# A change to a kernel

A Trainium2 kernel in raw Bass. Each change is traced through the code before it is run; then its result is given, and at the end why.

## The inputs

From the reference program:

~~~python
kernel_name = 'mk_gnn_preln_d4_gnn_r8_bb3ce4'
~~~

The reference program's inputs, by name, type and shape:

~~~text
x: float32 [6250, 64]
src: int32 [206250]
dst: int32 [206250]
edge_type_8: int32 [206250]
edge_weight: float32 [206250]
L0_gnn_W: float32 [64, 64]
L0_gnn_att_src: float32 [4, 16]
L0_gnn_att_dst: float32 [4, 16]
L0_gnn_bias: float32 [64]
L0_gnn_gamma: float32 [64]
L0_gnn_beta: float32 [64]
L1_gnn_weight: float32 [64, 64]
L1_gnn_bias: float32 [64]
L2_gnn_W: float32 [64, 64]
L2_gnn_b: float32 [64]
L3_gnn_basis1: float32 [4, 64, 64]
L3_gnn_comp1: float32 [8, 4]
L3_gnn_root1: float32 [64, 64]
L3_gnn_bias1: float32 [64]
L3_gnn_basis2: float32 [4, 64, 64]
L3_gnn_comp2: float32 [8, 4]
L3_gnn_root2: float32 [64, 64]
L3_gnn_bias2: float32 [64]
~~~

## The kernel

This version passes the check below. Parts that the changes do not touch are left out, as marked.

~~~python
import concourse.bass as bass
from concourse import mybir
from contextlib import ExitStack
NODES = 6250
EDGES = 206250
DIM = 64
HEADS = 4
CH = DIM // HEADS
RELS = 8
BASES = 4
SLOPE = 0.2
EPS = 1e-5
P = 128
WINDOWS = -(-NODES // P)
# ... lines 15 to 17 left out
LASTW = WINDOWS - 1
# ... lines 19 to 31 left out
CPW = WINDOWS + 1
COLV = WINDOWS + 2
GS = (10, 8, 8, 8, 8, 8)
G0 = (0, 10, 18, 26, 34, 42)
NG = len(GS)
assert sum(GS) == CPW
# ... lines 38 to 48 left out
def is_zero(dx):
    return isinstance(dx, int) and dx == 0
def gnn_stack(nc, x, src, dst, etype, eweight, w0, att_src, att_dst, bias0, gamma0, beta0, w1t, b1, w2t, b2,
              basis1, comp1, root1, bias1, basis2, comp2, root2, bias2, out):
    f32, i32, bf16 = mybir.dt.float32, mybir.dt.int32, mybir.dt.bfloat16
    ALU, ACT, AX = mybir.AluOpType, mybir.ActivationFunctionType, mybir.AxisListType
# ... lines 55 to 60 stand in the diff
        def sb(name, shape, dt=f32):
            return ctx.enter_context(nc.sbuf_tensor(name, shape, dt))
        def sem(name):
            return ctx.enter_context(nc.semaphore(name))
        X = sb("X", [P, WINDOWS, DIM])
# ... lines 66 to 69 left out
        Hp = sb("Hp", [P, WINDOWS, TW], bf16)
# ... lines 71 to 78 left out
        csA = sb("csA", [P, WINDOWS * CPW], bf16)
        cdtA = sb("cdtA", [P, WINDOWS * CPW], bf16)
        cdA = sb("cdA", [P, WINDOWS * CPW], bf16)
        ewB = sb("ewB", [P, WINDOWS * CPW])
        csA3, cdtA3, cdA3 = (v[:, :].rearrange("p (w c) -> p w c", w=WINDOWS) for v in (csA, cdtA, cdA))
        typS = Y[:, :, :].rearrange("p w c -> p (w c)")[:, 0:WINDOWS * CPW // 2].bitcast(bf16)
# ... lines 85 to 100 left out
        pidx = sb("pidx", [P, 6])
# ... lines 102 to 125 left out
        class Carve:
            def __init__(self, at=0):
                self.at = at
            def take(self, n, dt=f32):
                size = n * (2 if dt is bf16 else 4)
                size = -(-size // 32) * 32
                a = self.at
                self.at += size
                assert self.at <= ARENA, self.at
                v = arena[:, a // 4:(a + size) // 4]
                if dt is not f32:
                    v = v.bitcast(dt)
                return v[:, 0:n]
# ... lines 139 to 151 left out
        cv = Carve()
# ... lines 153 to 155 left out
        rec_at = cv.at
        rec = cv.take(ECOLS * REC, bf16)
        rec3 = rec.rearrange("p (j f) -> p j f", f=REC)
        raw_at = cv.at
        E = cv.take(NJ * (EW + 3), bf16).rearrange("p (j c) -> p j c", j=NJ)
        cv.at = max(cv.at, raw_at + 3 * 6464)
        small_at = cv.at
# ... lines 163 to 165 left out
        keym, rank, rk, w2c, isd, gd, t37, r2, colv, slot, oe, oscan, zero37, u37 = (cv.take(NJ) for _ in range(14))
# ... lines 167 to 171 left out
        cdS = cv.take(3 * CPW, bf16).rearrange("p (t c) -> p t c", t=3)
        cb = cv.take(CPW, bf16)
        tcode = cv.take(2 * P, bf16)
        rc = Carve(raw_at)
        srcI, dstI, typI = (rc.take(COLS, i32) for _ in range(3))
# ... lines 177 to 183 left out
        fs, fe, fz = (rc.take(4 * WINDOWS)[0:32].rearrange("p (t w) -> p t w", t=4) for _ in range(3))
        f1, f2, f3, f4 = (rc.take(WINDOWS)[0:32] for _ in range(4))
        cnt_junk = rc.take(WINDOWS * CPW, bf16)
        cv = Carve()
        BC = [cv.take(2 * GS[0] * P, bf16) for _ in range(3)]
        OT = [cv.take(2 * GS[0] * P, bf16) for _ in range(3)]
        OD = [cv.take(GS[0] * P, bf16).rearrange("p (k n) -> p k n", n=P) for _ in range(3)]
        W3W = PARTS * (DIM + HEADS)
        W3 = [cv.take(GS[0] * W3W, bf16).rearrange("p (k c) -> p k c", c=W3W) for _ in range(2)]
        WV = DIM + HEADS
        Wf = [cv.take(GS[0] * WV).rearrange("p (k c) -> p k c", c=WV) for _ in range(2)]
        Rf = [cv.take(GS[0] * WV).rearrange("p (k c) -> p k c", c=WV) for _ in range(2)]
        mx = [cv.take(GS[0] * HEADS).rearrange("p (k c) -> p k c", c=HEADS) for _ in range(2)]
        cdw = cv.take(CPW)
# ... lines 198 to 203 left out
        cv = Carve()
        CD = [cv.take(GS[0] * P, bf16).rearrange("p (k n) -> p k n", n=P) for _ in range(3)]
        CS = [cv.take(GS[0] * P, bf16).rearrange("p (k n) -> p k n", n=P) for _ in range(3)]
        AB = [cv.take(GS[0] * P, bf16) for _ in range(3)]
        ccs, ccd = cv.take(CPW), cv.take(CPW)
        c_OM = cv.take(MC * P, bf16).rearrange("p (m n) -> p m n", m=MC)
        c_part = cv.take(WIDE)
        c_Gm = cv.take(MC * DIM).rearrange("p (m c) -> p m c", m=MC)
        c_Rm = cv.take(MC * DIM).rearrange("p (m c) -> p m c", m=MC)
# ... lines 213 to 219 stand in the diff
        RG = [cv.take(GS[0] * RW, bf16).rearrange("p (k c) -> p k c", c=RW) for _ in range(2)]
        r_cdw = cv.take(CPW)
        r_OM = cv.take(MC * 2 * P, bf16).rearrange("p (m n) -> p m n", m=MC)
        r_Gm = cv.take(MC * DIM).rearrange("p (m c) -> p m c", m=MC)
# ... lines 224 to 229 left out
        cv = Carve(2 * HTN)
        qsrc, qdst, qtyp, qew, qrel = (cv.take(COLS) for _ in range(5))
# ... lines 232 to 240 left out
        late_at = cv.at
# ... lines 242 to 248 left out
        qI = [rc.take(COLS, i32) for _ in range(2)]
        s_load, s_edges, s_x, s_xtail = sem("s_load"), sem("s_edges"), sem("s_x"), sem("s_xtail")
        s_dstrow = sem("s_dstrow")
        s_wts, s_wts3, s_wr = sem("s_wts"), sem("s_wts3"), sem("s_wr")
        s_const, s_pool, s_dve = sem("s_const"), sem("s_pool"), sem("s_dve")
        s_var, s_std, s_centered, s_squared = sem("s_var"), sem("s_std"), sem("s_centered"), sem("s_squared")
        s_h, s_h1, s_hrest, s_h2, s_hparts = sem("s_h"), sem("s_h1"), sem("s_hrest"), sem("s_h2"), sem("s_hparts")
        s_w, s_hT, s_hTc, s_y, s_yc = sem("s_w"), sem("s_hT"), sem("s_hTc"), sem("s_y"), sem("s_yc")
        s_stat, s_statT, s_statD, s_statA, s_runs = (sem(n) for n in (
            "s_stat", "s_statT", "s_statD", "s_statA", "s_runs"))
        s_c0, s_c0T, s_keys = sem("s_c0"), sem("s_c0T"), sem("s_keys")
        s_self, s_pself, s_t0, s_th = sem("s_self"), sem("s_pself"), sem("s_t0"), sem("s_th")
        s_held, s_table, s_begin, s_out = sem("s_held"), sem("s_table"), sem("s_begin"), sem("s_out")
        k_step, k_cum, k_pref, k_rank, k_free = (sem(n) for n in ("k_step", "k_cum", "k_pref", "k_rank", "k_free"))
        k_pool, k_ov, k_ovp, k_oe, k_slot = (sem(n) for n in ("k_pool", "k_ov", "k_ovp", "k_oe", "k_slot"))
        k_exp, k_perm, k_code, k_ew, k_cd = (sem(n) for n in ("k_exp", "k_perm", "k_code", "k_ew", "k_cd"))
# ... lines 265 to 277 stand in the diff
        q_gath = [[sem(f"q{n}_gath{s}") for s in range(STOP)] for n in range(6)]
        q_zp, q_zt, q_zc, q_zo = sem("q_zp"), sem("q_zt"), sem("q_zc"), sem("q_zo")
        KINDS = ("attention", "count", "weight", "relation", "relation")
        NN = WINDOWS * NG
# ... lines 282 to 290 left out
        def _(sp):
            sp.dma_start(X[:, 0:LASTW, :],
                         x[0:LASTW * P, :].rearrange("(w p) c -> p w c", p=P)).then_inc(s_x, 16)
            sp.wait_ge(s_xtail, 1)
            sp.dma_start(X[0:TAIL, LASTW, :], x[LASTW * P:NODES, :]).then_inc(s_x, 16)
            sp.dma_start(dstB_i, dst[0:1, :].to_broadcast((P, COLS))).then_inc(s_dstrow, 16)
            sp.dma_start(dstI, dst).then_inc(s_edges, 16)
            sp.dma_start(srcI, src).then_inc(s_edges, 16)
            sp.dma_start(typI, etype).then_inc(s_edges, 16)
            sp.dma_start(ewraw, eweight).then_inc(s_edges, 16)
            for n, v in enumerate((bias0, gamma0, beta0, b1, b2, bias1, bias2)):
                sp.dma_start(rows[:, n, :], v.rearrange("(a c) -> a c", a=1).to_broadcast((P, DIM))).then_inc(s_wts3, 16)
            for n, (b, c, rt) in enumerate(((basis1, comp1, root1), (basis2, comp2, root2))):
                for half in (slice(0, DIM), slice(DIM, P)):
                    sp.dma_start(basis[half, n, :, :], b.rearrange("b i o -> i b o")).then_inc(s_wts3, 16)
                    sp.dma_start(Wr[half, n, RELS, :], rt).then_inc(s_wts3, 16)
                sp.dma_start(comp[:, n, :, :].rearrange("p r b -> p (r b)"),
                             c.rearrange("r b -> (r b)").rearrange("(a c) -> a c", a=1)
                             .to_broadcast((P, RELS * BASES))).then_inc(s_wts3, 16)
            with sp.Fori(0, WINDOWS) as d:
                sp.wait_ge(k_tcode, d + 2)
                sp.dma_start(codes[bass.ds(d, 1)].rearrange("o t c n -> c (o t) n"),
                             tcode[0:CPW, :].rearrange("c (t n) -> c t n", t=2)).then_inc(k_tdma, 16)
            sp.wait_ge(s_t0, 1)
            sp.dma_start(t0.rearrange("(w p) c -> p w c", p=P), Y[:, :, :]).then_inc(s_table, 16)
            sp.wait_ge(s_runs, 1)
            runs = sp.value_load(runs_i[0:1, 0:1], min_val=1, max_val=2)
            sp.wait_ge(k_tdma, 16 * (WINDOWS + 1))
            with sp.If(runs > 1):
                for to, of in ((qrel.bitcast(i32), src), (qI[0], dst), (qI[1], etype), (qew, eweight)):
# ... lines 321 to 347 stand in the diff
            sp.dma_start(out[LASTW * P:NODES, :], X[0:TAIL, LASTW, :]).then_inc(s_load, 16)
            sp.wait_ge(s_load, 32)
            sp.wait_ge(s_table, 16 * 6)
        @block.gpsimd
        def _(pool):
# ... lines 353 to 365 left out
            made = 0
            for n in range(2):
                for b in range(BASES):
                    of_base = basis[:, n, b, :][:, None, :].to_broadcast((P, RELS, DIM))
                    of_relation = comp[:, n, :, b][:, :, None].to_broadcast((P, RELS, DIM))
# ... lines 371 to 373 left out
                    made += 1
                    pool.wait_ge(s_wr, made)
                    if b > 0:
                        pool.tensor_tensor(total, total, term, ALU.add).then_inc(s_wr, 1)
                        made += 1
                        pool.wait_ge(s_wr, made)
            PA, PC = 24, 3
            at = [None, 0]
            def plink(ins, hold=False):
                at[1] += 1
                ins.then_inc(k_pool, 1)
                pool.wait_ge(k_pool, at[0] + at[1])
                if hold:
                    pool.sem_inc(s_held, 1)
            def places(dx, first):
                at[0], at[1] = (0 if first else dx * (PA + PC) - PC), 0
                c = pool.value_load(c0i[0:1, bass.ds(dx, 1)], min_val=0, max_val=COLS - 1)
                plink(pool.tensor_tensor(w2c, w2[:, bass.ds(c, NJ)], pbase[:, 0:1].to_broadcast((P, NJ)), ALU.add))
                plink(pool.tensor_copy(tgc, tg32[:, bass.ds(c, NJ)]), True)
                plink(pool.tensor_scalar(isd, w2c, pbase[:, 1:2], None, ALU.is_equal))
# ... lines 394 to 420 left out
                plink(pool.tensor_scalar(u37, colv, -1.0, float(CPW), ALU.mult, ALU.add))
# ... lines 422 to 424 left out
                assert at[1] == PA
            def untyped_codes(dx, base):
                at[0], at[1] = base, 0
# ... lines 428 to 433 left out
                assert at[1] == PC
            pool.wait_ge(s_keys, 1)
            places(0, True)
            with pool.Fori(1, WINDOWS) as d:
# ... lines 438 to 442 left out
            def gather_all(n, table, width, by, tables, both=False):
                pool.wait_ge(s_table, 16 * tables)
                with pool.Fori(0, WINDOWS) as w:
                    with pool.Fori(0, COLS // STOP) as i:
                        for s in range(STOP):
# ... lines 448 to 452 left out
                            if both:
# ... lines 454 to 468 left out
            def split_few(of, rest, to, v, hi, mid, lo):
                mlink(pool.tensor_copy(to[:, :, hi:hi + v], of))
                mlink(pool.tensor_tensor(rest, of, to[:, :, hi:hi + v], ALU.subtract))
# ... lines 472 to 474 left out
            def lowest(order, dx, g, v):
                n = dx * NG + g
                sz = GS[g]
                pool.wait_ge(f_mid, order * NN + n + 1)
                pool.tensor_tensor(W3[g % 2][:, 0:sz, 2 * v:3 * v], Rf[g % 2][:, 0:sz, 0:v],
                                   W3[g % 2][:, 0:sz, v:2 * v], ALU.subtract).then_inc(f_low, 1)
            def few_bc(a, n):
                return a[:, :, None].to_broadcast((P, MC, n))
            pool.wait_ge(s_table, 16 * 2)
            pool.wait_ge(s_begin, 1)
            with pool.If(runs > 1):
                gather_all(1, t0, WIDE, 0, 2, True)
            with pool.Else():
# ... lines 488 to 490 left out
                for g in range(NG):
# ... lines 492 to 496 left out
                    if g == 4:
                        pool.wait_ge(f_mexp, 1)
                        for h in range(HEADS):
                            mlink(pool.tensor_tensor(
                                Wm[:, :, h * CH:(h + 1) * CH], Gm[:, :, h * CH:(h + 1) * CH],
                                Wm[:, :, DIM + h:DIM + h + 1].to_broadcast((P, MC, CH)), ALU.mult))
                        split_few(Wm, Gm[:, :, 0:WV], W3m, WV, 0, WV, 2 * WV)
                with pool.Fori(1, WINDOWS) as d:
# ... lines 505 to 507 left out
            pool.wait_ge(s_begin, 2)
# ... lines 509 to 516 left out
            pool.wait_ge(s_begin, 3)
# ... lines 518 to 531 left out
            for n in (3, 4):
                pool.wait_ge(s_table, 16 * (n + 2))
                pool.wait_ge(s_begin, n + 1)
# ... lines 535 to 545 left out
        def _(act):
            for n, v in enumerate((att_src, att_dst)):
                act.dma_start(att[:, n, :], v.rearrange("h c -> (h c)").rearrange("(a c) -> a c", a=1)
                              .to_broadcast((P, DIM))).then_inc(s_wts, 16)
# ... lines 550 to 600 left out
            def evict_turned(dx):
                act.wait_ge(k_tr, dx + 2)
                act.wait_ge(k_tdma, dx * 16 + 16)
                act.activation(tcode[0:CPW, :], psb[5][0:CPW, 0:2 * P], ACT.Copy).then_inc(k_tcode, 1)
# ... lines 605 to 624 left out
            def highest(order, dx, g, v):
                n = dx * NG + g
                act.wait_ge(f_whole, 2 * order * NN + n + 3)
                act.wait_ge(f_scat, 2 * order * NN + n + 2)
                act.activation(W3[g % 2][:, 0:GS[g], 0:v], Wf[g % 2][:, 0:GS[g], 0:v], ACT.Copy).then_inc(f_high, 1)
            def middle(order, dx, g, v):
                n = dx * NG + g
                act.wait_ge(f_rest, order * NN + n + 1)
# ... lines 633 to 638 left out
            act.wait_ge(s_begin, 1)
# ... lines 640 to 664 left out
            act.wait_ge(s_begin, 2)
            with act.If(runs < 2):
                with act.Fori(0, WINDOWS) as d:
                    for g in range(NG):
                        n = d * NG + g
                        act.wait_ge(f_gath, n + NN + 4)
                        act.wait_ge(f_scat, n + NN + 1)
# ... lines 672 to 679 left out
            act.wait_ge(s_begin, 3)
# ... lines 681 to 689 left out
            for n in (3, 4):
                o = n - 3
                act.wait_ge(s_begin, n + 1)
                with act.If(runs < 2):
                    def gathered(dx, g):
                        for i in range(GS[g] // 2):
                            q = G0[g] // 2 + i
                            act.wait_ge(r_gath, dx * (CPW // 2) + (o * WINDOWS * (CPW // 2) + q + 1))
                            if i == 0:
                                act.wait_ge(r_scat, dx * NG + (o * NN + g + 1))
                            act.activation(RG[g % 2][:, 2 * i:2 * i + 2, :].rearrange("p k c -> p (k c)"),
                                           ps[q % 2][:, 0:2 * RW], ACT.Copy).then_inc(r_ev, 1)
# ... lines 702 to 713 left out
                    def relate(dx, first, last):
                        for g in range(NG):
                            if g < NG - 1:
                                gathered(dx, g + 1)
                            elif not last:
                                gathered(dx + 1, 0)
                            if not first:
# ... lines 721 to 731 left out
                    with act.Fori(1, LASTW) as d:
# ... lines 733 to 741 left out
        def _(pe):
            def turn(n):
                width = (WIDE, DIM, DIM)[n]
                hT = hT_first if n == 0 else hT_later
                def flips(c):
                    v = n * CHUNKS + c
                    pe.wait_ge(s_hparts, 4 * n + (1 if c < 4 else 2))
# ... lines 749 to 780 left out
            def prefix(dx, j, first):
                pe.wait_ge(k_cum, dx * NJ + j + 1)
                here, i = ring_before(j, 4)
                if here or not first:
# ... lines 785 to 792 left out
            def permute(dx, j):
                pe.wait_ge(k_exp, dx * NJ + j + 1 + NJ)
                if j == 0 and not is_zero(dx):
# ... lines 796 to 802 left out
            def turn_codes(dx):
# ... lines 804 to 806 left out
                pe.transpose(psb[5][0:CPW, 0:P], cdS[:, 0, :], identb[:, :])
                pe.transpose(psb[5][0:CPW, P:2 * P], cdS[:, 2, :], identb[:, :]).then_inc(k_tr, 1)
            def sort_body(dx, first, last):
                for t in range(NJ + LAG):
# ... lines 811 to 816 left out
                    if t == 22 and not first:
# ... lines 818 to 821 left out
            with pe.Fori(1, LASTW) as d:
# ... lines 823 to 843 left out
            def add_all(n, v):
                with pe.Fori(0, WINDOWS) as w:
                    with pe.Fori(0, COLS) as i:
# ... lines 847 to 866 left out
            with pe.If(runs > 1):
                with pe.Fori(0, WINDOWS) as w:
                    with pe.Fori(0, COLS) as i:
# ... lines 870 to 872 left out
                                  start=False, stop=True).then_inc(q_mm, 1)
            pe.sem_inc(f_gath, 3)
            pe.sem_inc(f_scat, 3)
            def gather(order, dx, g, attends):
# ... lines 877 to 883 stand in the diff
                    to = bank_at(g, k)
                    for a in range(PARTS):
                        if c < WINDOWS:
                            rhs = Hp[:, c, a * v:(a + 1) * v]
                        else:
                            rhs = Hp[:, bass.ds(dx, 1), a * v:(a + 1) * v].rearrange("p w c -> p (w c)")
                        last = pe.matmul(to[:, 0:v], OT[g % 3][:, k * P:(k + 1) * P], rhs, start=(a == 0),
                                         stop=(a == PARTS - 1 and not attends))
                    if attends:
                        for a in range(PARTS):
                            last = pe.matmul(to[:, DIM:WIDE], OT[g % 3][:, (sz + k) * P:(sz + k + 1) * P],
                                             tab[:, bass.ds(dx * 24 + a * 8, 8)], start=False, stop=(a == PARTS - 1))
                last.then_inc(f_gath, 1)
            def scatter(order, dx, g, v, used):
# ... lines 898 to 900 left out
                pe.wait_ge(f_low, n + (order * NN + 3))
                pe.wait_ge(f_ohd, n + (2 * order * NN + 1))
# ... lines 903 to 914 left out
            def edge_pass(order, v, used, attends):
                def body(dx, last):
                    for g in range(NG):
                        if g < NG - 2:
                            gather(order, dx, g + 2, attends)
                        elif not last:
                            gather(order, dx + 1, g + 2 - NG, attends)
                        scatter(order, dx, g, v, used)
                gather(order, 0, 0, attends)
                gather(order, 0, 1, attends)
                with pe.Fori(0, LASTW) as d:
                    body(d, False)
                body(LASTW, True)
            pe.wait_ge(s_begin, 1)
# ... lines 929 to 932 left out
            def build(dx, g):
                n = dx * NG + g
                pe.wait_ge(f_ohd, n + (NN + 1))
                pe.wait_ge(f_whole, n + (NN + 1))
# ... lines 937 to 940 left out
                last.then_inc(f_gath, 1)
            def apply(dx, g):
# ... lines 943 to 945 left out
                pe.wait_ge(f_whole, n + (NN + 3))
                if g % 3 == 0:
                    pe.wait_ge(f_accout, dx * 2 + (2 * WINDOWS + h + 1))
                for k in range(GS[g]):
                    c = G0[g] + k
# ... lines 951 to 961 left out
            pe.wait_ge(s_begin, 2)
            with pe.If(runs > 1):
                add_all(2, DIM + 1)
            with pe.Else():
                build(0, 0)
                def count(dx, last):
                    for g in range(NG):
                        if g < NG - 1:
                            build(dx, g + 1)
                        elif not last:
                            build(dx + 1, 0)
                        apply(dx, g)
                with pe.Fori(0, LASTW) as d:
                    count(d, False)
                count(LASTW, True)
            turn(1)
            pe.wait_ge(s_begin, 3)
            with pe.If(runs > 1):
                add_all(3, WIDE)
            with pe.Else():
                edge_pass(1, DIM, 3 * DIM + 8, False)
            turn(2)
            for n in (3, 4):
                o = n - 3
                pe.wait_ge(s_begin, n + 1)
                with pe.If(runs > 1):
                    add_all(n + 1, RELS * DIM)
                with pe.Else():
# ... lines 990 to 996 stand in the diff
                            if not (is_zero(dx) and q < 2 and o == 0):
                                pe.wait_ge(r_ev, pairs + (q if q == 0 else q - 1))
                            for k in (2 * i, 2 * i + 1):
                                c = G0[g] + k
                                rhs = Hp[:, c, 0:RW] if c < WINDOWS else \
                                    Hp[:, bass.ds(dx, 1), 0:RW].rearrange("p w c -> p (w c)")
                                last = pe.matmul(ps[q % 2][:, (k % 2) * RW:(k % 2 + 1) * RW],
                                                 rOT[g % 3][:, k * P:(k + 1) * P], rhs, start=True, stop=True)
                            last.then_inc(r_gath, 1)
                    def scatter_typed(one_hot, rows_of, starts, stops):
                        for b in range(2):
                            for q in range(4):
                                last = pe.matmul(ps[2 + q][:, b * RW:(b + 1) * RW],
                                                 one_hot[32 * q:32 * q + 32, b * P:(b + 1) * P],
# ... lines 1011 to 1013 left out
                    def scatter_rows(dx, g):
                        n6 = dx * NG + g
                        pe.wait_ge(r_ev, dx * (CPW // 2) + (o * WINDOWS * (CPW // 2) + (G0[g] + GS[g]) // 2))
                        pe.wait_ge(r_oh, n6 + (o * NN + 1))
# ... lines 1018 to 1021 left out
                        last.then_inc(r_scat, 1)
                        if g == NG - 1:
# ... lines 1024 to 1027 left out
                            last.then_inc(r_sum, 1)
# ... lines 1029 to 1050 left out
                    def relate(dx, first, last):
                        for g in range(NG):
                            if g < NG - 1:
                                gather_rows(dx, g + 1)
                            elif not last:
                                gather_rows(dx + 1, 0)
                            if not first:
# ... lines 1058 to 1067 left out
                    with pe.Fori(1, LASTW) as d:
# ... lines 1069 to 1074 left out
        def _(dve):
# ... lines 1076 to 1080 left out
            def bc(a, n):
                return a[:, :, None].to_broadcast((*a.shape, n)) if len(a.shape) == 2 else \
                    a[:, :, :, None].to_broadcast((*a.shape, n))
            def along(n, m=WINDOWS):
                return rows[:, n, :][:, None, :].to_broadcast((P, m, DIM))
# ... lines 1086 to 1103 left out
            def split_h():
# ... lines 1105 to 1110 left out
                for h, ws in enumerate(HALVES):
                    dve.wait_ge(s_h2, 2 * n + h + 1)
                    dve.tensor_tensor(Hp[:, ws, 0:DIM], tmp[:, ws, :], Hp[:, ws, 2 * DIM:3 * DIM],
                                      ALU.subtract).then_inc(s_hparts, 1)
# ... lines 1115 to 1151 left out
            link(dve.tensor_copy(pidx[:, 0:1], pidx_i[:, :]))
            link(dve.tensor_scalar(pidx[:, 1:2], pidx[:, 0:1], 1.0, None, ALU.add))
            link(dve.tensor_scalar(pidx[:, 2:3], pidx[:, 0:1], float(P), None, ALU.mult))
            link(dve.tensor_scalar(pidx_i[:, :], pidx_i[:, :], 5, None, ALU.arith_shift_right))
            link(dve.tensor_copy(pidx[:, 4:5], pidx_i[:, :]))
            link(dve.tensor_scalar(pidx[:, 3:4], pidx[:, 4:5], 2.0, None, ALU.mult))
            link(dve.tensor_scalar(winrow[:, :], iota[:, 0:WINDOWS], float(P), None, ALU.mult))
            link(dve.tensor_scalar(before_b[:, :], iota[:, 0:P], pidx[:, 0:1], None, ALU.is_gt))
# ... lines 1160 to 1165 left out
            link(dve.tensor_scalar(w2[:, 0:COLS], dstB, pidx[:, 2:3], 0.0, ALU.is_lt, ALU.add, accum_out=c0f[:, 0:1]))
# ... lines 1167 to 1232 left out
            at = [None, 0]
            def klink(ins):
                at[1] += 1
                ins.then_inc(k_step, 1)
                dve.wait_ge(k_step, at[0] + at[1])
# ... lines 1238 to 1243 left out
            def cumulate(dx, j, first):
# ... lines 1245 to 1249 left out
                if j == 0:
                    dve.tensor_scalar(cum[:, 0, :], iotab[:, 0:KEYS], keym[:, 0:1], None, ALU.is_equal).then_inc(k_cum, 1)
# ... lines 1252 to 1262 left out
            def expand(dx, j):
# ... lines 1264 to 1272 left out
                dve.tensor_scalar(OS[:, j % CRING, :], iotab[:, 0:P], slot[:, j:j + 1], None,
                                  ALU.is_equal).then_inc(k_exp, 1)
            def evict_weights(dx):
                dve.wait_ge(k_code, dx + 1)
                by_field = ps[4][:, 2 * COLV:EW].rearrange("p (f c) -> p c f", f=3)[:, 0:CPW, :]
                dve.tensor_reduce(ewB[:, bass.ds(dx * CPW, CPW)], by_field, AX.X, ALU.add).then_inc(k_ew, 1)
# ... lines 1279 to 1348 left out
            for to, of in ((mrel, m_dst), (msrel, m_src)):
                link(dve.tensor_tensor(m_t, of, m_far, ALU.add))
                link(dve.tensor_tensor(to[:, :, :], m_t[:, None, :].to_broadcast((P, WINDOWS, MC)),
                                       bc(winrow[:, :], MC), ALU.subtract))
            link(dve.tensor_tensor(mtyp8[:, :, :], iota[:, 0:8][:, None, :].to_broadcast((P, MC, 8)), bc(m_typ, 8),
                                   ALU.is_equal))
# ... lines 1355 to 1369 left out
            link(dve.tensor_copy(amax[:, :, :], stA[:, 0:4][:, None, :].to_broadcast((P, WINDOWS, HEADS))))
# ... lines 1371 to 1380 left out
            def highest_scores():
# ... lines 1382 to 1387 left out
                four = ident[:, None, :].to_broadcast((P, HEADS, P))
# ... lines 1389 to 1391 left out
                with dve.Fori(0, WINDOWS) as w:
                    with dve.Fori(0, COLS // STOP) as i:
                        for s in range(STOP):
                            count = index_column(0, w, i, s)
                            dve.tensor_scalar(qSf, iota[:, 0:P], qrel[:, bass.ds(i * STOP + s, 1)], None, ALU.is_equal)
# ... lines 1397 to 1411 left out
            def every_edge(n, kind, v):
                dve.tensor_copy(qrel, qsrc if kind == "count" else qdst)
                settle()
                with dve.Fori(0, WINDOWS) as w:
                    if kind == "relation":
                        dve.memset(qZ, 0.0)
                    with dve.Fori(0, COLS // STOP) as i:
                        for s in range(STOP):
                            col = bass.ds(i * STOP + s, 1)
                            count = index_column(n, w, i, s)
                            dve.tensor_scalar(qS, iotab[:, 0:P], qrel[:, col], None, ALU.is_equal)
                            dve.wait_ge(q_gath[n][s], (w * (COLS // STOP) + i + 1) * (32 if kind == "attention" else 16))
                            if kind == "attention":
# ... lines 1425 to 1434 left out
                            elif kind == "count":
                                dve.tensor_copy(qW[:, 0:DIM], qG[:, 0:DIM])
                                dve.memset(qW[:, DIM:DIM + 1], 1.0)
                            elif kind == "weight":
                                dve.tensor_scalar(qW[:, 0:DIM], qG[:, 0:DIM], qew[:, col], None, ALU.mult)
                                dve.tensor_scalar(qW[:, DIM:WIDE], iota[:, 0:RELS], qtyp[:, col], None, ALU.is_equal)
                            else:
                                dve.tensor_scalar(q8, iota[:, 0:RELS], qtyp[:, col], None, ALU.is_equal)
                                settle()
                                dve.tensor_tensor(qW.rearrange("p (r c) -> p r c", r=RELS),
                                                  qG[:, 0:DIM][:, None, :].to_broadcast((P, RELS, DIM)),
# ... lines 1446 to 1457 left out
                            if kind == "relation":
# ... lines 1459 to 1465 left out
                    if kind == "relation":
# ... lines 1467 to 1519 left out
            link(dve.tensor_copy(agg[:, :, DIM:WV], pself))
            link(dve.tensor_tensor(X[:, :, :], X[:, :, :], along(2), ALU.add))
            dve.sem_inc(s_begin, 1)
            def flink(ins):
# ... lines 1524 to 1542 stand in the diff
                def one_hots(dx, g):
                    if g == 0:
                        flink(dve.tensor_copy(cdw, cdA3[:, bass.ds(dx, 1), :].rearrange("p w c -> p (w c)")))
                    dve.wait_ge(f_scat, dx * NG + (2 * order * NN + g + 1))
                    for k in range(GS[g]):
                        last = dve.tensor_scalar(OD[g % 3][:, k, :], iotab1[:, 0:P], cdw[:, G0[g] + k:G0[g] + k + 1], None,
                                                 ALU.is_equal)
                    last.then_inc(f_ohd, 1)
                def scores(dx, g):
                    dve.wait_ge(f_gath, dx * NG + (2 * order * NN + g + 4))
# ... lines 1553 to 1558 left out
                def weigh(dx, g):
                    n = dx * NG + (order * NN + g)
                    m = GS[g] // 2
                    if attends:
# ... lines 1563 to 1569 left out
                    else:
                        dve.wait_ge(f_gath, dx * NG + (2 * order * NN + g + 4))
                        for h in range(2):
                            ks = slice(h * m, (h + 1) * m)
                            w = ewB[:, bass.ds(dx * CPW + (G0[g] + h * m), m)]
# ... lines 1575 to 1577 left out
                def rest(dx, g):
                    n = dx * NG + (order * NN + g)
                    sz = GS[g]
                    dve.wait_ge(f_high, n + 1)
                    if counts:
                        t = typS[:, bass.ds(dx * CPW + G0[g], sz)]
                        dve.tensor_tensor(W3[g % 2][:, 0:sz, 3 * DIM:3 * DIM + RELS],
                                          iotab[:, 0:RELS][:, None, :].to_broadcast((P, sz, RELS)), bc(t, RELS),
                                          ALU.is_equal)
# ... lines 1587 to 1589 left out
                def evict(dx, h):
                    if h == 0:
                        dve.wait_ge(f_scat, dx * NG + (2 * order * NN + 3 + 3))
# ... lines 1593 to 1603 left out
                def few(dx):
                    for m in range(MC):
                        last = dve.tensor_scalar(OM[:, m, :], iotab[:, 0:P],
                                                 mrel[:, bass.ds(dx, 1), m:m + 1].rearrange("p w c -> p (w c)"), None,
                                                 ALU.is_equal)
                    last.then_inc(f_ohm, 1)
# ... lines 1610 to 1619 stand in the diff
                                scores(dx, g + 1)
                            one_hots(dx, g + 1)
                        elif not last:
                            if attends:
                                scores(dx + 1, 0)
                            one_hots(dx + 1, 0)
                        if g == 2 and not first:
                            evict(dx - 1, 1)
                        if g == 3:
                            few(dx)
                            if attends and first:
                                dve.wait_ge(f_mmx, 1)
                                dve.tensor_tensor(Dm[:, :, 0:HEADS], Dm[:, :, 0:HEADS], Dm[:, :, HEADS:8],
                                                  ALU.max).then_inc(f_mmx, 1)
# ... lines 1634 to 1642 stand in the diff
                body(0, True, False)
                with dve.Fori(1, LASTW) as d:
                    at[0], at[1] = d * S + (ofs + 1 - h_links), 0
                    body(d, False, False)
                at[0], at[1] = LASTW * S + (ofs + 1 - h_links), 0
                body(LASTW, False, True)
# ... lines 1649 to 1652 left out
            with dve.If(runs > 1):
                every_edge(1, "attention", WV)
            with dve.Else():
                dve.sem_inc(f_oht, 3)
# ... lines 1657 to 1662 stand in the diff
            link(dve.tensor_tensor(Hn[:, :, :], Hn[:, :, :], tmp[:, :, :], ALU.add))
            center(Hn[:, :, :])
            link(dve.tensor_tensor(tmp[:, :, :], tmp[:, :, :], bch(st[:, 2, :]), ALU.mult))
            link(dve.tensor_tensor(tmp[:, :, :], tmp[:, :, :], along(1), ALU.mult))
# ... lines 1667 to 1673 left out
            dve.sem_inc(s_begin, 1)
            def count_pass(ofs):
                def codes_of(dx):
                    flink(dve.tensor_copy(ccs[:, 0:WINDOWS], csA3[:, :, bass.ds(dx, 1)].rearrange("p w c -> p (w c)")))
                    flink(dve.tensor_copy(ccs[:, WINDOWS:CPW], csA3[:, bass.ds(dx, 1), WINDOWS:CPW].rearrange("p w c -> p (w c)")))
                    flink(dve.tensor_copy(ccd[:, 0:WINDOWS], cdA3[:, :, bass.ds(dx, 1)].rearrange("p w c -> p (w c)")))
                    flink(dve.tensor_copy(ccd[:, WINDOWS:CPW], cdA3[:, bass.ds(dx, 1), WINDOWS:CPW].rearrange("p w c -> p (w c)")))
                def one_hots(dx, g):
                    dve.wait_ge(f_gath, dx * NG + (NN + g + 1))
                    for k in range(GS[g]):
                        dve.tensor_scalar(CD[g % 3][:, k, :], iotab1[:, 0:P], ccd[:, G0[g] + k:G0[g] + k + 1], None,
                                          ALU.is_equal)
                        last = dve.tensor_scalar(CS[g % 3][:, k, :], iotab1[:, 0:P], ccs[:, G0[g] + k:G0[g] + k + 1], None,
                                                 ALU.is_equal)
                    last.then_inc(f_ohd, 1)
                def evict(dx, h):
                    if h == 0:
                        dve.wait_ge(f_scat, dx * NG + (NN + 3 + 3))
# ... lines 1692 to 1701 left out
                def few(dx):
                    for m in range(MC):
                        last = dve.tensor_scalar(c_OM[:, m, :], iotab[:, 0:P],
                                                 msrel[:, bass.ds(dx, 1), m:m + 1].rearrange("p w c -> p (w c)"), None,
                                                 ALU.is_equal)
                    last.then_inc(f_ohm, 1)
                def body(dx, first):
                    codes_of(dx)
                    for g in range(NG):
                        one_hots(dx, g)
                        if g == 2 and not first:
                            evict(dx - 1, 1)
                        if g == 3:
                            few(dx)
                        if g == 5:
                            evict(dx, 0)
                at[0], at[1] = ofs, 0
                body(0, True)
                with dve.Fori(1, WINDOWS) as d:
                    at[0], at[1] = d * 10 + (ofs - 3), 0
                    body(d, False)
                at[0], at[1] = ofs + 10 * WINDOWS - 3, 0
# ... lines 1724 to 1742 left out
            link(dve.tensor_scalar(typS, cdtA[:, :], float(P), pidx[:, 3:4], ALU.is_gt, ALU.add))
            link(dve.tensor_tensor(X[:, :, :], X[:, :, :], along(4), ALU.add))
            dve.sem_inc(s_begin, 1)
# ... lines 1746 to 1758 left out
            def relation_pass(o, ofs):
                def one_hots(dx, g):
                    if g == 0:
                        if not is_zero(dx):
                            dve.wait_ge(r_oh, dx * NG + o * NN)
                        flink(dve.tensor_copy(r_cdw, cdtA3[:, bass.ds(dx, 1), :].rearrange("p w c -> p (w c)")))
                    dve.wait_ge(r_scat, dx * NG + (o * NN + g + 1))
                    for k in range(GS[g]):
                        last = dve.tensor_scalar(RO[g % 2][:, k, :], iotab1[:, :], r_cdw[:, G0[g] + k:G0[g] + k + 1], None,
                                                 ALU.is_equal)
                    last.then_inc(r_oh, 1)
                def take_sums(dx):
                    dve.wait_ge(r_sum, dx + (o * WINDOWS + 1))
# ... lines 1772 to 1786 left out
                def few(dx):
                    for m in range(MC):
                        for b, bit in enumerate((m_b0, m_b1)):
                            last = dve.tensor_scalar(r_OM[:, m, b * P:(b + 1) * P], iotab[:, 0:P],
                                                     mrel[:, bass.ds(dx, 1), m:m + 1].rearrange("p w c -> p (w c)"),
                                                     bit[:, m:m + 1], ALU.is_equal, ALU.mult)
                    last.then_inc(f_ohm, 1)
                def body(dx, first, last):
# ... lines 1795 to 1804 stand in the diff
                            one_hots(dx + 1, 0)
                        if g == 1 and not first:
                            rest_of_sums(dx - 1)
                        if g == 3:
                            few(dx)
# ... lines 1810 to 1817 stand in the diff
                with dve.Fori(1, LASTW) as d:
                    at[0], at[1] = d * 2 + ofs, 0
                    body(d, False, False)
                at[0], at[1] = LASTW * 2 + ofs, 0
                body(LASTW, False, True)
# ... lines 1823 to 1828 left out
            link(dve.tensor_tensor(X[:, :, :], X[:, :, :], along(6), ALU.add))
            for n in (3, 4):
                dve.sem_inc(s_begin, 1)
                with dve.If(runs > 1):
# ... lines 1833 to 1839 stand in the diff
                if n == 3:
                    dve.wait_ge(s_table, 16 * 5)
                    link(dve.tensor_tensor(tmp[:, :, :], wide, along(5), ALU.add))
                    for ws in HALVES:
# ... lines 1844 to 1852 left out
def kernel(**inputs):
# ... lines 1854 to 1863 left out
    for name in _INS:
# ... lines 1865 to 1875 left out
        args.append(nc.dram_tensor(f"in_{name}", a.shape, _mybir.dt.from_np(a.dtype), kind="ExternalInput").ap())
    args.append(nc.dram_tensor("out_x", (NODES, DIM), _mybir.dt.float32, kind="ExternalOutput").ap())
# ... lines 1878 to 1880 left out
~~~

## The check

Each version is built for the chip and then run in the instruction-level simulator with its race detector on. The run must end, and the outputs must be finite and agree with the reference within bounds. A version can fail by a data race, a semaphore race, a deadlock, NaN or inf, wrong values, a read of memory that it has not written, or a refusal by the build. The simulator fills memory that was never written with NaN and refuses most reads of bytes that still belong to an earlier tile.

## Change 1, to the kernel above

~~~diff
--- before.py
+++ after.py
@@ -55,6 +55,7 @@
     t0 = nc.dram_tensor("rows_l0", (ROWS, WIDE), f32, kind="Internal").ap()
     td = nc.dram_tensor("rows_dst", (ROWS, 8), f32, kind="Internal").ap()
     th = [None] + [nc.dram_tensor(f"rows_h{n}", (ROWS, DIM), f32, kind="Internal").ap() for n in range(1, 5)]
+    hots = nc.dram_tensor("hots", (WINDOWS, P, CPW * P), bf16, kind="Internal").ap()
     codes = nc.dram_tensor("codes", (WINDOWS, 2, CPW, P), bf16, kind="Internal").ap()
     ctx = ExitStack()
     with ctx:
@@ -213,7 +214,6 @@
         CW = PARTS * DIM + 1
         c_W3m = cv.take(MC * CW, bf16).rearrange("p (m c) -> p m c", m=MC)
         cv = Carve()
-        rBC = [cv.take(GS[0] * P, bf16) for _ in range(3)]
         rOT = [cv.take(GS[0] * P, bf16) for _ in range(3)]
         RO = [cv.take(GS[0] * 2 * P, bf16).rearrange("p (k n) -> p k n", n=2 * P) for _ in range(2)]
         RW = PARTS * DIM
@@ -265,13 +265,15 @@
         k_tr, k_tcode, k_tdma = sem("k_tr"), sem("k_tcode"), sem("k_tdma")
         k_fl, k_flp, k_oc, k_mi = sem("k_fl"), sem("k_flp"), sem("k_oc"), sem("k_mi")
         f_bc = [sem(f"f_bc{a}") for a in range(3)]
+        f_kept = [sem(f"f_kept{a}") for a in range(3)]
+        f_hot = [sem(f"f_hot{a}") for a in range(3)]
         f_oht, f_ohd, f_gath, f_whole, f_high, f_rest, f_mid, f_low = (sem(n) for n in (
             "f_oht", "f_ohd", "f_gath", "f_whole", "f_high", "f_rest", "f_mid", "f_low"))
         f_mx, f_exp, f_scat, f_sum, f_accout, f_ohm, f_step = (sem(n) for n in (
             "f_mx", "f_exp", "f_scat", "f_sum", "f_accout", "f_ohm", "f_step"))
         f_mg, f_mstep, f_mmx, f_mexp, f_misc = (sem(n) for n in ("f_mg", "f_mstep", "f_mmx", "f_mexp", "f_misc"))
-        r_oht, r_oh, r_gath, r_ev, r_scat, r_sum = (sem(n) for n in (
-            "r_oht", "r_oh", "r_gath", "r_ev", "r_scat", "r_sum"))
+        r_oh, r_gath, r_ev, r_scat, r_sum = (sem(n) for n in (
+            "r_oh", "r_gath", "r_ev", "r_scat", "r_sum"))
         z_free, z_s, z_hi, z_rest, z_mid, z_low, z_t, z_tc, z_out, z_done = (sem(n) for n in (
             "z_free", "z_s", "z_hi", "z_rest", "z_mid", "z_low", "z_t", "z_tc", "z_out", "z_done"))
         q_load, q_idx, q_in, q_mm, q_ei, q_eo = (sem(n) for n in ("q_load", "q_idx", "q_in", "q_mm", "q_ei", "q_eo"))
@@ -321,27 +323,56 @@
                     sp.dma_start(to, of).then_inc(q_load, 16)
             sp.wait_ge(s_t0, 2)
             sp.dma_start(td.rearrange("(w p) c -> p w c", p=P), dtab[:, :, :]).then_inc(s_table, 16)
-            def load_codes(order, both, at):
-                sp.wait_ge(s_begin, at + 1)
-                with sp.Fori(0, WINDOWS) as d:
+            def hots_of(dx, g):
+                return hots[bass.ds(dx, 1), :, G0[g] * P:(G0[g] + GS[g]) * P].rearrange("o p n -> (o p) n")
+            def keep(dx, g):
+                sp.dma_start(hots_of(dx, g), OT[g % 3][:, 0:GS[g] * P]).then_inc(f_kept[g % 3], 16)
+            def load_codes():
+                sp.wait_ge(s_begin, 1)
+                def body(dx, first):
                     for g in range(NG):
-                        n = d * NG + g
-                        made = f_oht if order < 2 else r_oht
-                        sp.wait_ge(made, (order % 2) * NN + n + 1)
-                        to = (BC if order < 2 else rBC)[g % 3]
-                        of = codes[bass.ds(d, 1), 0:2 if both else 1, G0[g]:G0[g] + GS[g], :]
-                        m = (2 if both else 1) * GS[g] * P
-                        sp.dma_start(to[:, 0:m].rearrange("p (t c) -> p t c", t=2 if both else 1),
+                        sp.wait_ge(f_oht, dx * NG + g + 1)
+                        of = codes[bass.ds(dx, 1), 0:2, G0[g]:G0[g] + GS[g], :]
+                        sp.dma_start(BC[g % 3][:, 0:2 * GS[g] * P].rearrange("p (t c) -> p t c", t=2),
                                      of.rearrange("o t k n -> o t (k n)")
-                                     .to_broadcast((P, 2 if both else 1, GS[g] * P))).then_inc(f_bc[g % 3], 16)
+                                     .to_broadcast((P, 2, GS[g] * P))).then_inc(f_bc[g % 3], 16)
+                        if g >= 3:
+                            keep(dx, g - 3)
+                        elif not first:
+                            keep(dx - 1, g + 3)
+                body(0, True)
+                with sp.Fori(1, WINDOWS) as d:
+                    body(d, False)
+                for g in range(3, NG):
+                    sp.wait_ge(f_oht, LASTW * NG + g + 4)
+                    keep(LASTW, g)
+                for a in range(3):
+                    sp.wait_ge(f_kept[a], 16 * 2 * WINDOWS)
+            def load_hots(order):
+                sp.wait_ge(s_begin, order + 1 if order > 1 else 3)
+                o = order - 2
+                def body(dx, first):
+                    for g in range(NG):
+                        if order == 1:
+                            sp.wait_ge(f_gath, dx * NG + (2 * NN + g + 1))
+                        elif g >= 3:
+                            sp.wait_ge(r_gath, dx * (CPW // 2) + (o * WINDOWS * (CPW // 2) + G0[g - 2] // 2))
+                        elif not first:
+                            sp.wait_ge(r_gath, dx * (CPW // 2) + (o * WINDOWS * (CPW // 2)
+                                                                  + (G0[g + 3] + GS[g + 3] - CPW) // 2))
+                        to = (OT if order == 1 else rOT)[g % 3]
+                        sp.dma_start(to[:, 0:GS[g] * P], hots_of(dx, g)).then_inc(f_hot[g % 3], 16)
+                body(0, True)
+                with sp.Fori(1, WINDOWS) as d:
+                    body(d, False)
             with sp.If(runs < 2):
-                load_codes(0, True, 0)
+                load_codes()
             for n in range(1, 5):
                 sp.wait_ge(s_th, n)
                 sp.dma_start(th[n].rearrange("(w p) c -> p w c", p=P), Hn[:, :, :]).then_inc(s_table, 16)
                 if n > 1:
                     with sp.If(runs < 2):
-                        load_codes(n - 1, False, n)
+                        load_hots(n - 1)
             sp.wait_ge(s_out, 1)
             sp.dma_start(out[0:LASTW * P, :].rearrange("(w p) c -> p w c", p=P),
                          X[:, 0:LASTW, :]).then_inc(s_load, 16)
@@ -877,7 +908,10 @@
                 n = dx * NG + g
                 v = WIDE if attends else DIM
                 sz = GS[g]
-                pe.wait_ge(f_oht, n + (order * NN + 4))
+                if attends:
+                    pe.wait_ge(f_oht, n + 4)
+                else:
+                    pe.wait_ge(f_hot[g % 3], dx * 32 + (g // 3 + 1) * 16)
                 pe.wait_ge(f_whole, n + (2 * order * NN + 1))
                 for k in range(sz):
                     c = G0[g] + k
@@ -990,7 +1024,7 @@
                     if o == 0:
                         pe.sem_inc(r_scat, 2)
                     def gather_rows(dx, g):
-                        pe.wait_ge(r_oht, dx * NG + (o * NN + g + 4))
+                        pe.wait_ge(f_hot[g % 3], dx * 32 + ((o + 1) * 2 * WINDOWS + g // 3 + 1) * 16)
                         for i in range(GS[g] // 2):
                             q = G0[g] // 2 + i
                             pairs = dx * (CPW // 2) + o * WINDOWS * (CPW // 2)
@@ -1524,19 +1558,14 @@
                 at[1] += 1
                 ins.then_inc(f_step, 1)
                 dve.wait_ge(f_step, at[0] + at[1])
-            def turned_one_hots(dx, g, order, both, one_hot, of):
-                made = f_oht if order < 2 else r_oht
-                dve.wait_ge(f_bc[g % 3], dx * 32 + (order * 2 * WINDOWS + g // 3 + 1) * 16)
-                m = (2 if both else 1) * GS[g] * P
-                if order < 2:
-                    dve.wait_ge(f_gath, dx * NG + (2 * order * NN + g + 1))
-                elif g >= 3:
-                    dve.wait_ge(r_gath, dx * (CPW // 2) + ((order - 2) * WINDOWS * (CPW // 2) + G0[g - 2] // 2))
-                elif order > 2 or not is_zero(dx):
-                    dve.wait_ge(r_gath, dx * (CPW // 2) + ((order - 2) * WINDOWS * (CPW // 2)
-                                                           + (G0[g + 3] + GS[g + 3] - CPW) // 2))
-                dve.tensor_scalar(one_hot[g % 3][:, 0:m], of[g % 3][:, 0:m], pidx[:, 1:2], None,
-                                  ALU.is_equal).then_inc(made, 1)
+            def turned_one_hots(dx, g):
+                dve.wait_ge(f_bc[g % 3], dx * 32 + (g // 3 + 1) * 16)
+                if g >= 3 or not is_zero(dx):
+                    dve.wait_ge(f_kept[g % 3], dx * 32 + g // 3 * 16)
+                dve.wait_ge(f_gath, dx * NG + g + 1)
+                m = 2 * GS[g] * P
+                dve.tensor_scalar(OT[g % 3][:, 0:m], BC[g % 3][:, 0:m], pidx[:, 1:2], None,
+                                  ALU.is_equal).then_inc(f_oht, 1)
             def edge_pass(order, ofs, v, h_links, attends):
                 S = 2 * h_links + 1
                 counts = not attends
@@ -1610,10 +1639,10 @@
                 def body(dx, first, last):
                     for g in range(NG):
                         weigh(dx, g)
-                        if g < NG - 3:
-                            turned_one_hots(dx, g + 3, order, attends, OT, BC)
-                        elif not last:
-                            turned_one_hots(dx + 1, g + 3 - NG, order, attends, OT, BC)
+                        if attends and g < NG - 3:
+                            turned_one_hots(dx, g + 3)
+                        elif attends and not last:
+                            turned_one_hots(dx + 1, g + 3 - NG)
                         rest(dx, g)
                         if g < NG - 1:
                             if attends:
@@ -1634,9 +1663,9 @@
                         if g == 5:
                             evict(dx, 0)
                 at[0], at[1] = ofs, 0
-                for g in range(3):
-                    turned_one_hots(0, g, order, attends, OT, BC)
                 if attends:
+                    for g in range(3):
+                        turned_one_hots(0, g)
                     scores(0, 0)
                 one_hots(0, 0)
                 at[0], at[1] = ofs + 1, 0
@@ -1657,6 +1686,8 @@
                 dve.sem_inc(f_whole, 2)
                 dve.sem_inc(f_accout, 2)
                 edge_pass(0, OFS[0], WV, 2, True)
+                for a in range(3):
+                    dve.wait_ge(f_kept[a], 16 * 2 * WINDOWS)
             link(dve.reciprocal(ns[:, 0, :, :], agg[:, :, DIM:WV]))
             t4d = tmp[:, :, :].rearrange("p w (h c) -> p w h c", h=HEADS)
             link(dve.tensor_tensor(t4d, w4d, bc(ns[:, 0, :, :], CH), ALU.mult))
@@ -1795,10 +1826,6 @@
                     for g in range(NG):
                         if g == 0 and not first:
                             take_sums(dx - 1)
-                        if g < NG - 3:
-                            turned_one_hots(dx, g + 3, 2 + o, False, rOT, rBC)
-                        elif not last:
-                            turned_one_hots(dx + 1, g + 3 - NG, 2 + o, False, rOT, rBC)
                         if g < NG - 1:
                             one_hots(dx, g + 1)
                         elif not last:
@@ -1810,8 +1837,6 @@
                         if g == 5 and not first:
                             take_out(dx - 1)
                 at[0], at[1] = ofs, 0
-                for g in range(3):
-                    turned_one_hots(0, g, 2 + o, False, rOT, rBC)
                 one_hots(0, 0)
                 at[0], at[1] = ofs + 1, 0
                 body(0, True, False)
@@ -1833,7 +1858,6 @@
                     every_edge(n + 1, "relation", RELS * DIM)
                 with dve.Else():
                     if n == 3:
-                        dve.sem_inc(r_oht, 3)
                         dve.sem_inc(z_free, 1)
                         dve.sem_inc(z_done, 1)
                     relation_pass(n - 3, OFS[n])
~~~

### Trace

1. Hunks in order.
 - New DRAM `hots` of (49, 128, 50*128) bf16.
 - `rBC` removed, so `rOT`, `RO`, `RG`, `r_OM` and later carves move down 3*2560 = 7680 bytes.
 - Six semaphores, `f_kept[3]` and `f_hot[3]`, are added and `r_oht` goes.
 - SP: `load_codes` serves order 0 only and stores the first half of each `OT`; `load_hots` fills `OT`/`rOT` by DMA for orders 1 to 3.
 - PE `gather` waits on `f_oht` or `f_hot`; `gather_rows` waits on `f_hot`.
 - DVE `turned_one_hots` runs only when `attends`, with a new wait on `f_kept`; a final wait on `f_kept` follows `edge_pass(0, ...)`; the relation calls and `sem_inc(r_oht, 3)` go.

2. Is the new DRAM access well formed? `hots[bass.ds(dx, 1), :, a:b].rearrange("o p n -> (o p) n")` has o of count 1 and stride 128*6400, p of stride 6400, so the merge is regular. The SBUF side is `OT[g % 3][:, 0:GS[g] * P]`, 128 partitions and 1280 or 1024 elements, the same dtype. Partitions come from dim 0 and each row is one contiguous run, so descriptor counts are tiny. A plain bf16 copy from SP is legal.

3. Does a keep read the one-hots after they are made? `f_oht` starts at 3. With n = 6*dx + g, SP waits `dx * NG + g + 1` = n+1, which means n-2 one-hots made, so index n-3 is complete. First trip: g=3 waits 4, one-hot 0 is made, `keep(0, 0)`. Trip dx=1, g=0: waits 7, index 3 made, `keep(0, 3)`. Tail: g=3..5 at window 48 waits 295, 296, 297, meaning indices 291, 292, 293 are made; the total is 3+294 = 297, so it is reached.

4. May DVE overwrite an `OT` slot that a keep still reads? `dve.wait_ge(f_kept[g % 3], dx * 32 + g // 3 * 16)`. Index 3 (g=3, dx=0) waits for 16, the store of index 0. Index 6 (dx=1, g=0) waits for 32, the stores of 0 and 3. Index 291 waits 48*32+16 = 1552, that is 97 stores. Indices 0 to 2 skip it, rightly. The next store on one slot is issued only after a new one-hot, which waited for the full earlier count, so the Trainium skill's warning about two in-flight DMAs on one semaphore does not bite. The `f_gath` wait n+1 still covers PE's reading of the slot.

5. Can SP and DVE block each other? At iteration n SP needs one-hot n-3, issues load n, then keep n-3. DVE's one-hot n needs load n and keep n-3. Neither needs anything later. The three prologue one-hots need loads 0 to 2, allowed by the preset 3. No cycle.

6. `BC` slots: load n overwrites what one-hot n-3 read, and `f_oht` >= n+1 shows that finished. `f_bc` thresholds of 32 per window match two loads per slot per window, and no later pass uses it in the printed lines.

7. Does `hots` hold the right half? The load puts t=0, then t=1, at `GS[g] * P` elements each; the old later orders read `codes` with `0:1`, i.e. t=0, and compared to the same `pidx[:, 1:2]`. The kept half is `OT[..., 0:GS[g]*P]`, which equals that comparison. PE reads columns `k * P:(k + 1) * P`, k < GS[g], in order 1 and in the relation passes. Values agree.

8. Is every row of `hots` written and landed before it is read? Groups tile columns 0 to 50 and all 294 groups are stored. SP waits 16*98 on each `f_kept` before leaving `load_codes`; both stores and reads sit under `runs < 2`. DVE also waits for all of them before the arena is reused for `CD`, `CS`, `AB`, since `s_begin` 2 is later.

9. Order 1 slots. `f_gath` is 3+294+294 = 2NN+3 at the start. A load waits `n + 2*NN + 1`: loads 0 to 2 pass, load 3 waits for gather 0, load 293 for gather 290. Gather n waits `f_hot[g % 3] >= dx*32 + (g//3+1)*16`: n=3 needs 32, n=6 needs 48, n=293 needs 1568. Load n+3 follows gather n, which consumed load n's full count. No mixed completions.

10. Is the arena free at order 1's first load? `sp.wait_ge(s_begin, 3)` is the third increment, after the count pass and a linked `X` add. The old DVE wrote `OT` after that increment and its `f_bc` wait, with no stronger printed wait on PE than `f_gath` >= 2NN+1, already met. The `CD`/`CS` writes were consumed by PE through `f_ohd`, and the sums were taken before the add. That closes it.

11. Relation slots. With 25 pairs per window, load (dx, 3) waits dx*25 + o*1225 + 5, the end of group 0; load (dx, 5) waits +13, since G0[3]=26, the end of group 2. Load (dx, 0) for dx=1 waits 25-8 = 17 = (26+8)/2, the end of group 3; g=1 waits 21; g=2 waits 25. PE waits `dx*32 + ((o+1)*98 + g//3 + 1)*16`: o=0, g=0 needs 1584 after 1568 from order 1; o=1 starts at 3152 after 3136. All consistent.

12. The first three loads of order 3 have no `r_gath` wait, where the old code had one. Could PE still read `rOT` from pass 0? SP first passes `sp.wait_ge(s_th, 4)`. The data for `th[4]` is built from `wide` after `relation_pass(0)`, whose `take_sums` waits `r_sum` for the last window, incremented by PE after its last gathers; PE matmuls complete in order. The exact `s_th` line is left out, but it must follow the value it announces.

13. `order + 1 if order > 1 else 3`: order 2 waits `s_begin` >= 3 and order 3 waits 4, one less than PE's n+1 (4 and 5). Is something live at arena bytes 0 to 7680 then? The real gate is `s_th` >= 3 (or 4). `th[3]` holds activations finished after edge pass 1 and `turn(2)`, so `BC`, `OT`, `W3` and the turned operand have been consumed. Between that point and `s_begin` 4 the printed DVE work is `X` + `along(6)`, outside the arena; lines 1823-1828 are left out. For order 3, pass 0's sums are already used. Thinner than before, but no printed access conflicts. This stays the weakest place.

14. Removed waits and carves. `RO` is still guarded by `r_scat`, `r_cdw` by `r_oh`; `turned_one_hots` had no `flink`, so `S`, 2 per window and `OFS` are unchanged. The shift down stays within bytes the same pass already covered, and their writers start after `s_begin` 4. Order 2 writes only `rOT`, bytes 0 to 7680. Six new semaphores against one removed: the printed names stay within the 256 on the core, of which some are reserved, for a modest `STOP`, which is not shown.

15. Weighing: all counts, slots and contents check. The riskiest access is the early `rOT` load of orders 2 and 3, ordered by `sp.wait_ge(s_th, n)`; a race there would need arena use in lines not printed. The forecast is a pass, with a data race as the main alternative.

Verdict before the run: it passes the check (chance of passing: 80 in 100).

### Result

The version failed with a data race.

~~~text
RaceCondition: Single-core race (core 0)
READ(Hp) without proper synchronization with prior op WRITE(Hp) which is DVE instruction #23464, but this READ is only synchronized with DVE instructions through #23463.
Prior Instruction I-14945 : DVE TensorTensor wait:S[s_h2]>=13 out=[dt.bfloat16@Hp_set:[[10584, 128], [216, 28], [1, 64]]] in=[dt.float32@tmp_set:[[3136, 128], [1, 1792]], dt.bfloat16@Hp_set+128:[[10584, 128], [216, 28], [1, 64]]] op=AluOpType.subtract  update:S[s_hparts]++1
Current Instruction I-8534 :  PE Matmult wait:S[r_ev]>=1225 out=[dt.float32@PS_set:[[4096, 128], [1, 192]]] in=[dt.bfloat16@Hp_set:[[10584, 128], [1, 192]], dt.bfloat16@arena_set:[[32768, 128], [1, 128]]] start_tensor_calc=True stop_tensor_calc=True tile_size=(128, 128) tile_position=(0, 0) 
~~~

## Trying a fix

PE matmul I-8534 reads `Hp` window 0 after `r_ev` >= 1225. That is `pairs + q` with o=1, dx=0, q=0: the first gather of the second relation pass. DVE I-14945 is the `split_h` subtract for `s_h2` >= 13, so n=6, h=0, and it raises `s_hparts`. PE is ordered only through DVE #23463, not #23464. `s_begin` 5 follows the left-out end of the n == 3 block, likely with no wait after that split. Formerly `r_oht` also ordered PE behind DVE; now `gather_rows` waits on `f_hot`, raised by SP's DMA, which does not wait for the split. PE must wait for both halves. `turn(n)` waits 4n+1 and 4n+2, two increments per split, so splits 5 and 6 end at 12 and 14, or 2n+6. A wait at the reader covers both relation passes; `s_begin` 3 and 4 each follow a linked `X` add.

~~~diff
--- before.py
+++ after.py
@@ -1022,4 +1022,5 @@
                     add_all(n + 1, RELS * DIM)
                 with pe.Else():
+                    pe.wait_ge(s_hparts, 2 * n + 6)
                     if o == 0:
                         pe.sem_inc(r_scat, 2)
~~~

PE now waits for `s_hparts` 12 and 14, so both halves of the last split, and the parts that DVE awaited for it, precede every gather. The increments 13 and 14 come after PE's first relation pass, hence after the wait for 12. The risks are left-out increments of `s_hparts` that would shift these totals, or another ordering that only `r_oht` supplied late in the second relation pass. The printed counts agree, so a pass is likely. Chance of passing: 86 in 100.

The patched version passed the check.

The pass confirms that the missing order was PE behind the last split; the patched version was not run on a chip. The patch cures the fault and keeps the whole change. The wait for 12 was not tested alone and is likely spare, as `s_begin` 4 follows a linked `X` add. The totals 12 and 14 rest on left-out calls of `split_h`, inferred from `flips` and `s_h2`. A DVE wait before `dve.sem_inc(s_begin, 1)` would also serve.

## Why change 1 failed

The deciding rule is in the Trainium skill's PSUM page: an increment on a bare nop or semaphore op, with no covering wait or drain before it, is not a completion signal, while one attached to the engine instruction is. The bare `dve.sem_inc(s_begin, 1)` is of the first kind, `.then_inc(s_hparts, 1)` of the second. Before the change, PE's `r_oht` wait asked for 298, which with the preset 3 meant this pass's first turned one-hot, issued by DVE after the split. A chip could read stale `Hp` by the same rule; whether timing would expose it is not run.

The trace in hindsight. Step 14 went wrong. It set out to list the removed waits but closed only `RO`, `r_cdw` and the link counts. Step 11 checked the `f_hot` wait that replaced PE's `r_oht` wait only as protection for `rOT`. The other matmul operand, `rhs = Hp[:, c, 0:RW]`, was never visited, nor was `Hp` in order 1 under step 9. It was silently assumed that `s_begin` made DVE's earlier writes visible.

`split_h` prints `.then_inc(s_hparts, 1)`, and `dve.sem_inc(s_begin, 1)` stands alone at the top of `for n in (3, 4)`. The only printed PE wait on `s_hparts` in the failing version is in `flips`, where `4 * n + (1 if c < 4 else 2)` reaches at most 10 for `turn(2)`. Those lines showed the gap.

Step 13 did notice that `s_begin` was one lower for orders 2 and 3. The patched version keeps that lower gate and passes, so the check found no fault there. Step 15 went wrong with step 14: it named the early `rOT` load as the riskiest access and looked for a race only in the arena, while the race was on `Hp`, outside the arena.

To carry over. When a wait on one engine's increment is replaced by a wait on an increment from elsewhere, such as a DMA's, list every access behind the old wait that it also ordered, on all operands. Do not count a bare `sem_inc` as completion of earlier writes on that engine, unless the engine has itself waited for them or drained first.
